# A change to a kernel

A Trainium2 kernel in Tile. Each change is traced through the code before it is run; then its result is given, and at the end why.

## The inputs

The reference program's inputs, by name, type and shape:

~~~text
x: float32 [4, 512, 512]
itok_BxS_13_99985: int32 [4, 512]
ctx_2048: float32 [4, 512, 512]
L0_ffn_norm_w: float32 [512]
L0_ffn_gate_w: float32 [32, 512]
L0_ffn_w13: float32 [32, 512, 512]
L0_ffn_w2: float32 [32, 256, 512]
L0_ffn_shared_gate_w: float32 [512, 256]
L0_ffn_shared_up_w: float32 [512, 256]
L0_ffn_shared_down_w: float32 [256, 512]
~~~

## The kernel

This version passes the check below. Parts that the changes do not touch are left out, as marked.

~~~python
import math
from contextlib import ExitStack, nullcontext
import concourse.bass as bass
import concourse.tile as tile
from concourse import mybir
from concourse._compat import with_exitstack
F32 = mybir.dt.float32
I32 = mybir.dt.int32
U32 = mybir.dt.uint32
AF = mybir.ActivationFunctionType
ALU = mybir.AluOpType
AX = mybir.AxisListType
PSUM = bass.MemoryType.PSUM
DRAM = bass.MemoryType.DRAM
P = 128
T = 2048
D = 512
DC = D // P
GT = 4
G = T // (GT * P)
EX = 4
NT = T // P
XB = NT + EX - 1
E = 32
K = 4
C = 512
CM = 256
MJ = CM // P
I = 256
IC = I // P
SQ = 32
NB = 4
XA, XWA = 6, 64
XZ, XWB = 18, 32
XPA, XPB = P // XWA, P // XWB
NXA = XA // XPA
NX = NXA + (XZ - XA) // XPB
LOW = ((26, 240), (29, 228))
SL = CM + XWA
NS = E * SL
RW = D + 2 * K + 1
FAR = 20000.0
PAD = NB * P
F16 = mybir.dt.float16
TOKENS_PER_EXPERT = 25000 // EX
LN_EPS = 1e-5
RMS_EPS = 1e-6
EXP_ZERO = -87.33654
# ... lines 49 to 64 left out
):
    nc = tc.nc
    const = ctx.enter_context(tc.tile_pool(name="const", bufs=1))
    dram = ctx.enter_context(tc.tile_pool(name="dram", bufs=1, space=DRAM))
    keep = ctx.enter_context(tc.tile_pool(name="keep", bufs=1))
    small = ctx.enter_context(tc.tile_pool(name="small", bufs=2))
    ps_t = ctx.enter_context(tc.tile_pool(name="ps_t", bufs=2, space=PSUM))
    ps_m = ctx.enter_context(tc.tile_pool(name="ps_m", bufs=3, space=PSUM))
    ps_o = ctx.enter_context(tc.tile_pool(name="ps_o", bufs=2, space=PSUM))
    ps_s = ctx.enter_context(tc.tile_pool(name="ps_s", bufs=1, space=PSUM))
    second = ctx.enter_context(ExitStack())
    mid = second.enter_context(tc.tile_pool(name="mid", bufs=2, side="right"))
    cols = second.enter_context(tc.tile_pool(name="cols", bufs=2, side="right"))
    first = ctx.enter_context(ExitStack())
    ctx_pool = first.enter_context(tc.tile_pool(name="ctx", bufs=1))
    xpool = first.enter_context(tc.tile_pool(name="xpool", bufs=2))
    h_dram = dram.tile([T, RW], F32, name="h_dram")
    s_dram = dram.tile([NS + T * K, RW], F32, name="s_dram")
    eo_last = dram.tile([E, D], F32, name="eo_last")
    tok_sb = const.tile([P, NT], I32, name="tok_sb")
    nc.sync.dma_start(tok_sb, tok)
    acc = keep.tile([P, NT, D], F32, name="acc")
    cT = ctx_pool.tile([P, EX, DC, D], F32, name="cT")
    def context(e):
        return nc.sync.dma_start(cT[:, e], ctxT[e].rearrange("(c p) f -> p c f", p=P))
    matrices = [context(e) for e in range(EX - 1)]
    gate_sb = const.tile([P, DC, E], F32, name="gate_sb")
    nw = const.tile([P, DC], F32, name="nw")
    nwq = const.tile([P, DC], F32, name="nwq")
    shw13 = keep.tile([P, DC, 2 * I], F32, name="shw13")
    shw2 = keep.tile([P, IC, D], F32, name="shw2")
    none = ctx_pool.tile([P, NB, RW], F32, name="none")
    def second_inputs(after_):
        for dst_, src in (
            (nw, norm_w),
            (nwq, norm_wq),
            (gate_sb, gateT.rearrange("(c p) e -> p c e", p=P)),
            (shw13[:, :, :I], sh_gate.rearrange("(c p) f -> p c f", p=P)),
            (shw13[:, :, I:], sh_up.rearrange("(c p) f -> p c f", p=P)),
            (shw2, sh_down.rearrange("(c p) d -> p c d", p=P)),
            (out[T:, :].rearrange("(p j) d -> p j d", j=NB), none[:, :, :D]),
        ):
            behind(nc.sync.dma_start(dst_, src), after_, mybir.DependencyClass.Sync)
    def const_iota(shape, pattern, name, base=0, channel=0):
        t = const.tile(shape, F32, name=name)
        nc.gpsimd.iota(t, pattern, base=base, channel_multiplier=channel, allow_small_or_imprecise_dtypes=True)
        return t
    iota_q = const_iota([P, P], [[1, P]], "iota_q")
    row_b = const_iota([P, XB], [[P, XB]], "row_b", channel=1)
    tok1 = const_iota([P, NT], [[1, NT]], "tok1", base=1, channel=NT)
    ones16 = const.tile([P, P], F16, name="ones16")
    nc.vector.memset(ones16, 1.0)
    tri16 = const.tile([P, P], F16, name="tri16")
    nc.vector.tensor_scalar(tri16, iota_q, row_b[:, 0:1], None, ALU.is_gt)
    iota16 = const.tile([P, P], F16, name="iota16")
    nc.vector.tensor_copy(iota16, iota_q)
    tok16 = const.tile([P, NT], F16, name="tok16")
    nc.vector.tensor_copy(tok16, tok1)
    ident = const.tile([P, P], F32, name="ident")
    at_hand = nc.vector.tensor_scalar(ident, iota_q, row_b[:, 0:1], None, ALU.is_equal)
    mhalf = const.tile([P, 2, GT], F32, name="mhalf")
    nc.vector.memset(mhalf, -0.5)
    early = const.tile([P, 1], F32, name="early")
    nc.scalar.activation(early, mhalf[:, 0, 0:1], AF.Silu)
    iota_e = const_iota([P, E], [[1, E]], "iota_e")
    spare = const_iota([P, NT, K], [[K * P, NT], [P, K]], "spare", base=NS, channel=1)
    nc.gpsimd.memset(none, 0.0)
    nc.gpsimd.iota(
        none[:, :, RW - 1 :], [[1, NB], [0, 1]], base=T, channel_multiplier=NB, allow_small_or_imprecise_dtypes=True
    )
    minus = const.tile([P, 2], F32, name="minus")
    nc.vector.memset(minus, -1.0)
    euler = const.tile([P, GT, K], F32, name="euler")
    nc.vector.memset(euler, math.e)
    def rank_rows(after_):
        rank_x = const_iota([P, NX], [[XPA, NX]], "rank_x")
        nc.gpsimd.iota(
            rank_x[:, NXA:], [[XPB, NX - NXA]], base=XA, channel_multiplier=0, allow_small_or_imprecise_dtypes=True
        )
        part = const.tile([P, 2], F32, name="part")
# ... lines 145 to 154 left out
    def split(s, pool, name, block=F32):
        shape = list(s.shape)
        si = pool.tile(shape, I32, tag="si" + name, name="si")
        nc.vector.tensor_copy(si, s)
        both = []
        for op, by, n, dtype in ((ALU.arith_shift_right, 7, "blk", block), (ALU.bitwise_and, P - 1, "row", F32)):
            vi = pool.tile(shape, I32, tag="vi" + n + name, name="vi")
            nc.vector.tensor_single_scalar(vi, si, by, op)
            v = pool.tile(shape, dtype, tag=n + name, name=f"{n}_{name}")
            nc.vector.tensor_copy(v, vi)
            both.append(v)
        return both
    def behind(ins, other, kind=mybir.DependencyClass.NoSync):
        tc.add_manual_dep(
            ins.ins,
            other.ins.name,
            mybir.DependencyInfo(kind, mybir.DependencyReason.DATA),
            reason="order",
        )
    def apart(ins, others, reason):
        for o in others:
            tc.declare_no_dep(ins.ins, o.ins, reason=reason)
    ge = ctx_pool.tile([P, EX + 1, NT], F16, name="ge")
# ... lines 178 to 183 left out
    xm = ctx_pool.tile([P, EX, NT], F16, name="xm")
# ... lines 185 to 187 left out
    pc_ = ps_s.tile([n, 1], F32, tag="sm", name="pc_")
    nc.tensor.matmul(pc_, xm_, ones16[:, 0:1], start=True, stop=True)
    cb = ctx_pool.tile([n, P], F16, name="cb")
    nc.vector.tensor_copy(cb, pc_.to_broadcast([n, P]))
    px = ps_o.tile([P, n], F32, tag="po", name="px")
    nc.tensor.matmul(px, tri16, xm_, start=True, stop=False)
    nc.tensor.matmul(px, cb, tri16[:n, :n], start=False, stop=True)
    pf = ps_m.tile([P, EX + 1], F32, tag="mm", name="pf")
    nc.tensor.matmul(pf, cb, tri16[:n, 0 : n + 1 : NT], start=True, stop=True)
    xv = ctx_pool.tile([P, EX, NT], F32, name="xv")
    nc.vector.tensor_tensor(xv, px.rearrange("p (e t) -> p e t", e=EX), xm, ALU.mult)
    xrow = const.tile([P, NT], F32, name="xrow")
    nc.vector.tensor_reduce(xrow, xv.rearrange("p e t -> p t e"), AX.X, ALU.add)
    xblk, xq = split(xrow, ctx_pool, "x", F16)
    xa = ctx_pool.tile([P, NT, P], F16, name="xa")
    xbt = ctx_pool.tile([P, NT, NT], F16, name="xbt")
    xb16 = ctx_pool.tile([P, NT, NT], F16, name="xb16")
    nc.vector.tensor_tensor(
        xbt,
        iota16[:, :NT].unsqueeze(1).to_broadcast([P, NT, NT]),
        xblk.unsqueeze(2).to_broadcast([P, NT, NT]),
        ALU.is_equal,
    )
    nc.vector.tensor_tensor(xb16, xbt, tok16.unsqueeze(2).to_broadcast([P, NT, NT]), ALU.mult)
    pi = ps_s.tile([P, NT], F32, tag="sm", name="pi")
    for i in range(NT):
        nc.vector.tensor_scalar(xa[:, i, :], iota16, xq[:, i : i + 1], None, ALU.is_equal)
        nc.tensor.matmul(pi, xa[:, i, :], xb16[:, i, :], start=(i == 0), stop=(i == NT - 1))
    xtok = const.tile([P, NT], I32, name="xtok")
    sorted_ = nc.vector.tensor_scalar(xtok, pi, -1.0, None, ALU.add)
    idle_ = ps_m.tile([P, GT * P], F32, tag="mm", name="idle_")
    def turn_over(n, after_):
        for q in range(n):
            ins = nc.tensor.matmul(
                idle_,
                xa[:, q, :],
                xa[:, 4 * (q % 4) : 4 * (q % 4) + 4, :].rearrange("p i t -> p (i t)"),
                start=True,
                stop=True,
            )
            behind(ins, after_, mybir.DependencyClass.Sync)
    turn_over(10, sorted_)
    fi = ctx_pool.tile([P, EX - 1], I32, name="fi")
    behind(nc.vector.tensor_scalar(fi, pf[:, 1:EX], float(T - 1), None, ALU.min), sorted_)
    nc.vector.tensor_single_scalar(fi, fi, 7, ALU.arith_shift_right)
    fe = ctx_pool.tile([P, EX - 1], F32, name="fe")
    nc.vector.tensor_tensor(fe, fi, iota_e[:, 1:EX], ALU.add)
    xb = ctx_pool.tile([P, XB, EX - 1], F32, name="xb")
    nc.vector.tensor_tensor(
        xb,
        iota_e[:, :XB].unsqueeze(2).to_broadcast([P, XB, EX - 1]),
        fe.unsqueeze(1).to_broadcast([P, XB, EX - 1]),
        ALU.is_ge,
    )
    be = ctx_pool.tile([P, XB], F32, name="be")
    nc.vector.tensor_reduce(be, xb, AX.X, ALU.add)
    be_i = ctx_pool.tile([P, XB], I32, name="be_i")
    nc.vector.tensor_copy(be_i, be)
    bl_i = ctx_pool.tile([P, XB], I32, name="bl_i")
    nc.vector.tensor_tensor(bl_i, iota_e[:, :XB], be, ALU.subtract)
    xs_ = ctx_pool.tile([P, EX + 1], F32, name="xs_")
    nc.vector.tensor_copy(xs_, pf)
    xw = ctx_pool.tile([P, XB], F32, name="xw")
    nc.vector.scalar_tensor_tensor(xw, be, -float(P), row_b, ALU.mult, ALU.add)
    valid = ctx_pool.tile([P, XB], F32, name="valid")
# ... lines 253 to 258 left out
    xmv = ctx_pool.tile([P, NT, 2], F32, name="xmv")
    xr = ctx_pool.tile([P, NT], F32, name="xr")
    loads, roots, powers, reads, adds_x, fronts = [], [], [], [], [], []
    on_pool = []
    def in_turn(ins):
        if on_pool:
            behind(ins, on_pool[-1])
        on_pool.append(ins)
    def x_block(j):
        ins = nc.gpsimd.indirect_dma_start(
            out=acc[:, j, :],
            out_offset=None,
            in_=x,
            in_offset=bass.IndirectOffsetOnAxis(ap=xtok[:, j : j + 1], axis=0),
        )
        apart(ins, reads + adds_x, "of blocks before")
        loads.append(ins)
        in_turn(ins)
    def x_moments(j):
        st = small.tile([P, nc.vector.BN_STATS_DIM], F32, tag="st", name=f"st_a{j}")
        ins = nc.vector.bn_stats(st, acc[:, j, :])
        nc.vector.bn_aggr(xmv[:, j, :], st)
        return ins
    def x_root(j, n=1):
        js = slice(j, j + n)
        ve = small.tile([P, GT], F32, tag="ve", name="ve")
        nc.vector.tensor_scalar(ve[:, :n], xmv[:, js, 1], LN_EPS, None, ALU.add)
        ins = nc.gpsimd.tensor_tensor(xr[:, js], ve[:, :n], mhalf[:, 0, :n], ALU.pow)
        apart(ins, powers, "of blocks before")
        roots.extend([ins] * n)
        in_turn(ins)
    def queued(after_):
        return tc.issue_after(after_.ins) if after_ is not None else nullcontext()
    downs, ups_, turned, turns, halves = [], [], [], [], []
    off = {}
    hn_, xT_, aT_, ups, made, held = {}, {}, {}, {}, {}, {}
    copies = []
    regs = {}
    def x_registers(b):
# ... lines 298 to 301 left out
        with queued(downs[-1] if downs else None):
            off[b] = nc.tensor.value_load(be_i[0:1, b : b + 1], min_val=0, max_val=min(b, EX - 1))
        with queued(adds_x[-1] if adds_x else halves[-1] if halves else None):
            dv = nc.vector.value_load(bl_i[0:1, b : b + 1], min_val=0, max_val=NT - 1)
# ... lines 306 to 310 left out
    def hold(b):
# ... lines 312 to 316 left out
        held[b] = ctx_pool.tile([P, DC, D], F32, tag="held", name=f"held{b}", bufs=2)
# ... lines 318 to 324 left out
    def x_norm(b):
# ... lines 326 to 328 left out
        rv = xpool.tile([P, 2], F32, tag="rv", name="rv", bufs=3)
# ... lines 330 to 335 left out
        hn_[b] = xpool.tile([P, D], F32, tag="hn", name="hn")
# ... lines 337 to 359 left out
    def turn_block(src, tag, name, eng, after_=None):
        t = xpool.tile([P, DC, P], F32, tag=tag, name=name)
        if eng is None:
            n, copies = DC // 2, []
            for h, copy in ((0, nc.scalar.copy), (n, nc.vector.tensor_copy)):
                tp = ps_t.tile([P, n, P], F32, tag="tp", name="tp")
# ... lines 366 to 371 left out
        tp = ps_t.tile([P, DC, P], F32, tag="tp", name="tp")
# ... lines 373 to 379 left out
    def up(b, fs, after_=None):
        if fs[0] == 0:
            ups[b] = ps_m.tile([P, DC, P], F32, tag="mm", name="pp")
# ... lines 383 to 395 left out
    def gate(b):
        s = xpool.tile([P, DC, P], F32, tag="s", name="s")
        nc.scalar.activation(s, ups[b], AF.Silu)
        aT_[b] = xpool.tile([P, DC, P], F32, tag="aT", name="aT")
        made[b] = nc.vector.tensor_tensor(aT_[b], s, ups[b], ALU.mult)
    def down(b):
        po = ps_o.tile([P, D], F32, tag="po", name="po")
# ... lines 403 to 422 left out
    def xattn():
        def fetched(*js):
            for j in js:
                x_block(j)
# ... lines 427 to 457 left out
        for b in range(XB):
            j = GT * (b // 2 + 1)
            if j < NT and b % 2 == 0:
                for i in range(j, j + GT):
                    st = x_moments(i)
                    if i == GT:
                        behind(st, made[0])
                x_root(j, GT)
                if j == GT:
# ... lines 467 to 469 left out
            if b + 3 < XB:
                x_norm(b + 3)
                if not b:
                    behind(powers[-1], made[0])
            if 0 < b < XB - 2:
                hold(b + 2)
# ... lines 476 to 498 left out
            for late_, what in ((3, spread), (4, number)):
                if j >= late_ and (j - late_) % GT == GT - 1:
                    if what is number:
                        count((j - late_) // GT)
                    what((j - late_) // GT)
    hs, h2T, tops = {}, {}, {}
    row_puts, out_puts, out_puts_l = [], [], []
    tails = []
    slot = const.tile([P, NT, K], I32, name="slot")
    before_ = [const.tile([P, E], F16, name=f"before{g}") for g in range(G + 1)]
    nc.vector.memset(before_[0], 0.0)
    mv2 = cols.tile([P, NT, 2], F32, name="mv2", bufs=1)
    rs = cols.tile([P, NT, 2], F32, name="rs", bufs=1)
    nb = cols.tile([P, NT, 2], F32, name="nb", bufs=1)
    r1 = cols.tile([P, NT], F32, name="r1", bufs=1)
    def settle(j):
        st = small.tile([P, nc.vector.BN_STATS_DIM], F32, tag="st", name=f"st_b{j}")
        nc.vector.bn_stats(st, acc[:, j, :])
        nc.vector.bn_aggr(mv2[:, j, :], st)
        v = mv2[:, j, 1:2]
        nc.vector.tensor_scalar(rs[:, j, 0:1], v, LN_EPS, None, ALU.add)
        nc.vector.scalar_tensor_tensor(rs[:, j, 1:2], rs[:, j, 0:1], RMS_EPS, v, ALU.mult, ALU.add)
        in_turn(nc.gpsimd.tensor_tensor(rs[:, j, :], rs[:, j, :], mhalf[:, 0, :2], ALU.pow))
    def norm(j):
        g, i = j // GT, j % GT
        if i == 0:
            hs[g] = cols.tile([P, GT, RW], F32, tag="h", name=f"h{g}", bufs=3)
        nc.vector.scalar_tensor_tensor(nb[:, j, :], rs[:, j, :], mv2[:, j, 0:1], minus, ALU.mult, ALU.mult)
        nc.vector.tensor_scalar(r1[:, j : j + 1], rs[:, j, 0:1], 1.0, None, ALU.add)
        for dst_, n, scale in ((hs[g][:, i, :D], 1, rs[:, j, 1:2]), (acc[:, j, :], 0, r1[:, j : j + 1])):
            ins = nc.scalar.activation(dst_, acc[:, j, :], AF.Identity, bias=nb[:, j, n : n + 1], scale=scale)
            apart(ins, adds_x[j + XB - NT + 1 :] + reads[j + XB - NT + 1 :], "of blocks that come later")
            fronts.append(ins)
    def turn_row(j, after_):
        g, i = j // GT, j % GT
        if i == 0:
            h2T[g] = cols.tile([P, DC, GT * P], F32, tag="h2T", name=f"h2T{g}", bufs=G)
        tp = ps_t.tile([P, DC, P], F32, tag="tp", name="tp")
        for c in range(DC):
            behind(nc.tensor.transpose(tp[:, c, :], hs[g][:, i, c * P : (c + 1) * P], ident), after_)
        rows = slice(i * P, (i + 1) * P)
        n = DC // 2
        nc.vector.tensor_tensor(
            h2T[g][:, :n, rows], tp[:, :n, :], nw[:, :n].unsqueeze(2).to_broadcast([P, n, P]), ALU.mult
        )
        for c in range(n, DC):
            nc.scalar.mul(h2T[g][:, c, rows], tp[:, c, :], nw[:, c : c + 1])
    def put_rows(table, index, src, puts, group):
        put = nc.gpsimd.indirect_dma_start(
            out=table,
            out_offset=bass.IndirectOffsetOnAxis(ap=index, axis=0),
            in_=src,
            in_offset=None,
        )
        if puts:
            tc.declare_no_dep(put.ins, group=group, reason="they write different rows")
        tc.add_to_no_dep_group(group, put.ins)
        puts.append(put)
        return put
    def route(g):
        pc = ps_t.tile([P, P], F32, tag="tp", name="pc")
        for c in range(DC):
            for i in range(GT):
                nc.tensor.matmul(
                    pc[i * E : (i + 1) * E, :],
                    gate_sb[:, c, :],
# ... lines 565 to 568 left out
        lT = tops[g] = mid.tile([P, P], F32, tag="lT", name=f"lT{g}")
        nc.scalar.copy(lT, pc)
    def choose(g, after_=None):
        lT = tops[g]
        pl = ps_s.tile([P, GT, E], F32, tag="sm", name="pl")
        ins = nc.tensor.transpose(pl.rearrange("p i e -> p (i e)"), lT, ident)
        if after_ is not None:
            behind(ins, after_)
        lg = mid.tile([P, GT, E], F32, tag="lg", name=f"lg{g}")
        nc.vector.tensor_copy(lg, pl)
        mx = mid.tile([P, GT], F32, tag="mx", name=f"mx{g}")
        nc.vector.tensor_reduce(mx, lg, AX.X, ALU.max)
        nc.vector.tensor_tensor(lg, lg, mx.unsqueeze(2).to_broadcast([P, GT, E]), ALU.subtract)
        nc.vector.tensor_scalar(lg, lg, EXP_ZERO, None, ALU.max)
        top = mid.tile([P, GT, 8], F32, tag="top", name=f"top{g}")
        idx = mid.tile([P, GT, 8], U32, tag="idx", name=f"idx{g}")
# ... lines 585 to 587 left out
        ex = mid.tile([P, GT, K], F32, tag="ex", name=f"ex{g}")
        if g < G - 1:
            nc.vector.memset(ex[:, :, 0:1], 1.0)
            nc.gpsimd.tensor_tensor(ex[:, :, 1:], euler[:, :, 1:], top[:, :, 1:K], ALU.pow)
        else:
            nc.scalar.activation(ex, top[:, :, 0:K], AF.Exp)
        tops[g] = idx, ex
    def spread(g):
        h = hs[g]
        idx, ex = tops[g]
        ef = h[:, :, D : D + K]
# ... lines 599 to 601 left out
        oh = mid.tile([P, GT, K, E], F32, tag="oh", name=f"oh{g}")
        nc.vector.tensor_tensor(
            oh,
            iota_e.unsqueeze(1).unsqueeze(1).to_broadcast([P, GT, K, E]),
            ef.unsqueeze(3).to_broadcast([P, GT, K, E]),
            ALU.is_equal,
        )
        mask = mid.tile([P, GT, E], F32, tag="mask", name=f"mask{g}")
# ... lines 610 to 612 left out
        own = mid.tile([P, E], F16, tag="own", name=f"own{g}")
# ... lines 614 to 616 left out
    def count(g):
        oh, mask, own, ex = tops[g]
        pn = ps_s.tile([P, E], F32, tag="sm", name="pn")
        for m, src, first_ in ((ones16, before_[g], True), (tri16, own, False)):
            behind(nc.tensor.matmul(pn, m, src, start=first_, stop=not first_), ups_[-1])
        tops[g] = oh, mask, pn, ex
    def number(g):
        oh, upto, pn, ex = tops[g]
        h = hs[g]
        ins = nc.vector.tensor_tensor(upto, upto, pn.unsqueeze(1).to_broadcast([P, GT, E]), ALU.add)
        if g < G - 1:
            behind(ins, adds_x[-1])
        nc.vector.tensor_tensor(oh, oh, upto.unsqueeze(2).to_broadcast([P, GT, K, E]), ALU.mult)
        at = mid.tile([P, GT, K], F32, tag="at", name=f"at{g}")
        nc.vector.tensor_reduce(at, oh, AX.X, ALU.add)
        has = mid.tile([P, GT, K], F32, tag="has", name=f"has{g}")
        nc.vector.tensor_scalar(has, at, float(SL), None, ALU.is_le)
        nc.vector.scalar_tensor_tensor(at, hs[g][:, :, D : D + K], float(SL), at, ALU.mult, ALU.add)
        js = slice(g * GT, (g + 1) * GT)
        nc.vector.scalar_tensor_tensor(at, at, -1.0, spare[:, js, :], ALU.add, ALU.subtract)
        nc.vector.tensor_tensor(at, at, has, ALU.mult)
        last_ = nc.vector.tensor_tensor(slot[:, js, :], at, spare[:, js, :], ALU.add)
        sm = mid.tile([P, GT], F32, tag="smx", name=f"smx{g}")
        behind(nc.vector.tensor_reduce(sm, ex, AX.X, ALU.add), last_)
        nc.vector.reciprocal(sm, sm)
        nc.vector.tensor_tensor(
            h[:, :, D + K : D + 2 * K], ex, sm.unsqueeze(2).to_broadcast([P, GT, K]), ALU.mult
        )
        behind(nc.vector.tensor_copy(h[:, :, RW - 1], xtok[:, g * GT : (g + 1) * GT]), last_)
        tails.append(
            lambda: nc.sync.dma_start(
                h_dram[g * GT * P : (g + 1) * GT * P, :].rearrange("(i p) w -> p i w", p=P), h
            )
        )
        if g != G - 2:
            while tails:
                tails.pop()()
    def scatter_one(j, k):
        g, i = j // GT, j % GT
        ins = put_rows(s_dram, slot[:, j, k : k + 1], hs[g][:, i, :], row_puts, "rows")
        behind(ins, on_pool[-1])
        return ins
    def scatter(j):
        for k in range(K):
            scatter_one(j, k)
    def base(j):
        return put_rows(out, xtok[:, j : j + 1], acc[:, j, :], out_puts, "base")
    to_put = []
    def step(product):
        if to_put:
            behind(to_put.pop(0)(), product, mybir.DependencyClass.Sync)
    def ranks():
        pn = ps_s.tile([P, E], F32, tag="sm", name="pn")
        nc.tensor.matmul(pn, ones16, before_[G], start=True, stop=True)
        n_e = slots.tile([P, E], F32, name="n_e")
        nc.vector.tensor_copy(n_e, pn)
        key = slots.tile([P, E], F32, name="key")
        nc.vector.scalar_tensor_tensor(key, n_e, float(E), iota_e, ALU.mult, ALU.subtract)
        grid = slots.tile([P, E, E], F32, tag="grid", name="grid")
        nc.vector.tensor_tensor(
            grid,
            key.unsqueeze(1).to_broadcast([P, E, E]),
            key.unsqueeze(2).to_broadcast([P, E, E]),
            ALU.is_gt,
        )
        rank = slots.tile([P, E], F32, name="rank")
        nc.vector.tensor_reduce(rank, grid, AX.X, ALU.add)
        def of(ranks_, n, name):
            pick = grid[:, :n, :]
            nc.vector.tensor_tensor(
                pick,
                ranks_.unsqueeze(2).to_broadcast([P, n, E]),
                rank.unsqueeze(1).to_broadcast([P, n, E]),
                ALU.is_equal,
            )
            nc.vector.tensor_tensor(pick, pick, iota_e.unsqueeze(1).to_broadcast([P, n, E]), ALU.mult)
            er = const.tile([P, n], F32, name=name)
            nc.vector.tensor_reduce(er, pick, AX.X, ALU.add)
            return er
        er = of(iota_e, E, "er")
        er_i = const.tile([P, E], I32, name="er_i")
        nc.vector.tensor_copy(er_i, er)
        er_x = of(rank_x, NX, "er_x")
        lim = slots.tile([P, E], F32, name="lim")
        more = slots.tile([P, E], F32, name="more")
# ... lines 702 to 710 left out
        over = slots.tile([P, 1], F32, name="over")
        nc.vector.tensor_reduce(over, lim, AX.X, ALU.add)
        over_i = const.tile([P, 1], I32, name="over_i")
        nc.vector.tensor_copy(over_i, over)
        return er, er_x, er_i, over_i
    HD = D // 2
    muls_s, adds_s = [], []
    def glu_up(xT, w13t, name):
        aT = cols.tile([P, IC, GT * P], F32, tag="aT", name=f"aT_{name}")
        for f in range(IC):
            pg = ps_m.tile([P, GT * P], F32, tag="mm", name="pg")
            pu = ps_m.tile([P, GT * P], F32, tag="mm", name="pu")
            for ps, fo in ((pg, f), (pu, IC + f)):
                for c in range(DC):
                    ins = nc.tensor.matmul(
                        ps, w13t[:, c, fo * P : (fo + 1) * P], xT[:, c, :], start=(c == 0), stop=(c == DC - 1)
                    )
# ... lines 728 to 731 left out
            s = mid.tile([P, GT * P], F32, tag="silu", name="s")
# ... lines 733 to 735 left out
    def glu_down(aT, w2t, i):
        po = ps_o.tile([P, D], F32, tag="po", name="po")
        for f in range(IC):
            ins = nc.tensor.matmul(
                po, aT[:, f, i * P : (i + 1) * P], w2t[:, f, :], start=(f == 0), stop=(f == IC - 1)
            )
        step(ins)
        return po
    def shared(g, aT):
        for i in range(GT):
            j = g * GT + i
            po = glu_down(aT, shw2, i)
            adds_s.append(nc.vector.tensor_tensor(acc[:, j, :], acc[:, j, :], po, ALU.add))
            to_put.append(lambda j=j: base(j))
    def blanks(after_):
        n = NS // (P * NB)
        ins = nc.sync.dma_start(
            s_dram[:NS, :].rearrange("(n p j) w -> p n (j w)", j=NB, p=P),
            none.rearrange("p j w -> p (j w)").unsqueeze(1).to_broadcast([P, n, NB * RW]),
        )
        behind(ins, after_, mybir.DependencyClass.Sync)
# ... lines 757 to 771 left out
    late = ctx.enter_context(tc.tile_pool(name="late", bufs=2))
    wts_a = ctx.enter_context(tc.tile_pool(name="wts_a", bufs=2))
    third = ctx.enter_context(ExitStack())
    slots = third.enter_context(tc.tile_pool(name="slots", bufs=1))
# ... lines 776 to 782 left out
    def weights(r, e=None):
# ... lines 784 to 786 left out
        a = wts.tile([P, DC, 2 * I], F32, tag="w13", name=f"w13_{r}")
        rows = w13[bass.ds(e, 1)].rearrange("o (p c) f -> p (o c) f", c=DC)
        for c in range(DC):
            load(a[:, c : c + 1], rows[:, c : c + 1])
        b = wts.tile([P, IC, D], F32, tag="w2", name=f"w2_{r}")
        rows = w2[bass.ds(e, 1)].rearrange("o (c p) d -> p (o c) d", p=P)
        for c in range(IC):
            load(b[:, c : c + 1], rows[:, c : c + 1])
        return a, b
    s_rows = s_dram[:NS, :].rearrange("(e s) w -> e s w", s=SL)
    on_sync = []
    def load(*args):
        on_sync.append(nc.sync.dma_start(*args))
    def expert(r):
        with queued(on_sync[-4] if len(on_sync) >= 4 else None):
            return nc.sync.value_load(er_i[0:1, r : r + 1], min_val=0, max_val=E - 1)
    def fetch_parts(z, rows):
        for q in range(P // SQ):
            load(
                z[q * SQ : (q + 1) * SQ, :, :],
                rows[:, :, q * P : (q + 1) * P].rearrange("o (r b) w -> b (o r) w", b=SQ),
            )
    def fetch(r):
        z = late.tile([P, CM // SQ, P], F32, tag="z", name=f"z_{r}", bufs=AHEAD + 1)
        of = late.tile([P, MJ, RW - D], F32, tag="of", name=f"of_{r}", bufs=AHEAD + 1)
        rows = s_rows[bass.ds(expert(r), 1), :CM, :]
        fetch_parts(z, rows)
        load(of, rows[:, :, D:].rearrange("o (j p) w -> p (o j) w", p=P))
        return z, of
    def fetch_x(rs_, name):
        m = P // len(rs_)
        z = late.tile([P, P // SQ, P], F32, tag="z_x", name=f"z_{name}", bufs=2)
        of = late.tile([P, 1, RW - D], F32, tag="of_x", name=f"of_{name}", bufs=2)
        num = late.tile([P, XPB], F32, tag="num_x", name=f"num_{name}", bufs=2)
        for i, r in enumerate(rs_):
            rows = s_rows[bass.ds(expert(r), 1), CM : CM + m, :]
            if m == SQ:
                load(z[:, i, :], rows[:, :, :D].rearrange("o s (q c) -> (o q) s c", c=P))
            else:
                fetch_parts(z[:, i * m // SQ : (i + 1) * m // SQ, :], rows)
            rows = rows.rearrange("o s w -> (o s) w")
            load(of[i * m : (i + 1) * m, 0, :], rows[:, D:])
            load(num[:m, i : i + 1], rows[:, RW - 1 :])
        return z, of, num
    def turn_parts(z, name, after_=None):
        n = z.shape[1] * SQ
        xT = late.tile([P, DC, n], F32, tag=f"xT{n}", name=f"xT_{name}", bufs=2)
        ins = nc.vector.transpose(
            xT.rearrange("p c (r b) -> p r c b", b=SQ), z.rearrange("p r (a c) -> p r c a", c=DC)
        )
        if after_ is not None:
            behind(ins, after_)
        h = 2 if n > P else DC
        ins = nc.vector.tensor_tensor(
            xT[:, :h, :], xT[:, :h, :], nwq[:, :h].unsqueeze(2).to_broadcast([P, h, n]), ALU.mult
        )
        for c in range(h, DC):
            nc.scalar.mul(xT[:, c, :], xT[:, c, :], nwq[:, c : c + 1])
        return xT, ins
    def tokens_of(num, to, last_):
        ins = nc.vector.tensor_copy(to, num)
        if last_ is not None:
            behind(ins, last_)
        return to
    def given(of, e, name, last_=None):
        n = of.shape[1]
        ws = last.tile([P, n, K], F32, tag=f"ws{n}", name=f"ws_{name}", bufs=2)
        ins = nc.vector.scalar_tensor_tensor(
            ws, of[:, :, :K], e, of[:, :, K : 2 * K], ALU.is_equal, ALU.mult
        )
        if last_ is not None:
            behind(ins, last_)
        wt = last.tile([P, n], F32, tag=f"wt{n}", name=f"wt_{name}", bufs=3)
        nc.vector.tensor_reduce(wt, ws, AX.X, ALU.add)
        return wt
    def turn(xg, name):
        xT = late.tile([P, DC, P], F32, tag=f"xT{P}", name=f"xT_{name}", bufs=2)
        tp = ps_t.tile([P, DC, P], F32, tag="tp", name="tp")
        for c in range(DC):
            nc.tensor.transpose(tp[:, c, :], xg[:, 0, c:D:DC], ident)
        nc.vector.tensor_tensor(xT, tp, nwq.unsqueeze(2).to_broadcast([P, DC, P]), ALU.mult)
        return xT
    adds = {}
    EO = 7
    def weighted(po, wt, name, tag, m=P):
        eo = last.tile([P, D], F32, tag=tag, name=f"eo_{name}", bufs=EO if tag == "eo" else 2)
        nc.scalar.mul(eo[:m, :], po[:m, :], wt[:m, :])
        return eo
    def push(eo, dst, group=None):
        put = nc.gpsimd.indirect_dma_start(
            out=out,
            out_offset=bass.IndirectOffsetOnAxis(ap=dst, axis=0),
# ... lines 879 to 884 left out
        if group is not None:
            if group in adds:
                tc.declare_no_dep(put.ins, group=group, reason="of one expert: other rows")
            tc.add_to_no_dep_group(group, put.ins)
            adds[group] = put
    def width(r):
        return min([CM] + [n for r_, n in LOW if r >= r_])
    def up_rank(xT, w13t, n, name, after_):
        pg = ps_m.tile([P, IC, CM], F32, tag="mm", name="pg")
        pu = [
            ps_m.tile([P, CM], F32, tag="mm", name="pu"),
            ps_t.tile([P, CM], F32, tag="tp", name="pu"),
        ]
        for ps, f in [(pg[:, f, :n], f) for f in range(IC)] + [(pu[f][:, :n], IC + f) for f in range(IC)]:
            for c in range(DC):
                last_up = nc.tensor.matmul(
                    ps, w13t[:, c, f * P : (f + 1) * P], xT[:, c, :n], start=(c == 0), stop=(c == DC - 1)
                )
        s = last.tile([P, IC, CM], F32, tag="silu", name="s", bufs=2)
        nc.scalar.activation(s[:, :, :n], pg[:, :, :n], AF.Silu)
        aT = last.tile([P, IC, CM], F32, tag="aTm", name=f"aT_{name}", bufs=2)
        for f in range(IC):
            ins = nc.vector.tensor_tensor(aT[:, f, :n], s[:, f, :n], pu[f][:, :n], ALU.mult)
            behind(ins, after_)
        if P < n < CM:
            nc.vector.memset(aT[:, :, n:], 0.0)
        return aT, ins, last_up
    def w2_sums(w2t, r):
        (b11, b12), (b21, b22) = [[w2t[:, f, j * HD : (j + 1) * HD] for j in range(2)] for f in range(IC)]
        t1, t2, t3, t4 = [last.tile([P, HD], F32, tag=f"t{i}", name=f"t{i}_r{r}") for i in range(1, 5)]
        for dst_, x_, y_ in ((t1, b12, b11), (t2, b22, t1), (t3, b22, b12), (t4, b21, t2)):
            nc.vector.tensor_tensor(dst_, x_, y_, ALU.subtract)
        return {1: b11, 2: b21, 3: b22, 4: t4, 5: t1, 6: t2, 7: t3}
    def down_rank_by_halves(aT, R, wt, to, r):
        (a11, a12), (a21, a22) = [[aT[:, f, i * P : (i + 1) * P] for f in range(IC)] for i in range(2)]
        s1, s2, s4 = [last.tile([P, P], F32, tag=f"s{i}", name=f"s{i}_r{r}") for i in (1, 2, 4)]
# ... lines 921 to 924 left out
        L = {1: a11, 2: a12, 3: s4, 4: a22, 5: s1, 6: s2, 7: a21}
        p12 = ps_o.tile([P, 2, HD], F32, tag="po", name="po")
        p5 = ps_o.tile([P, HD], F32, tag="po", name="po")
        eo = [last.tile([P, 2, HD], F32, tag="eo", name=f"eo_{r}_{j}", bufs=EO) for j in range(2)]
        def product(ps, i, first_):
            return nc.tensor.matmul(ps, L[i], R[i], start=first_, stop=True, skip_group_check=True)
        def put(i, j, ps):
            nc.scalar.mul(eo[i][:, j, :], ps, wt[:, i : i + 1])
        def add(i, j, ps):
            nc.vector.scalar_tensor_tensor(eo[i][:, j, :], ps, wt[:, i : i + 1], eo[i][:, j, :], ALU.mult, ALU.add)
# ... lines 935 to 952 left out
    def down_rank(aT, w2t, wt, to, n, r):
        for j in range(MJ):
            m = min(P, n - j * P)
            po = ps_o.tile([P, D], F32, tag="po", name="po")
            for f in range(IC):
                nc.tensor.matmul(
                    po[:m, :], aT[:, f, j * P : j * P + m], w2t[:, f, :], start=(f == 0), stop=(f == IC - 1)
                )
            eo = weighted(po, wt[:, j : j + 1], f"{r}_{j}", "eo", m)
            push(eo[:m, :], to[:m, j : j + 1], f"rank{r}")
    def up_block(xT, ws, name, after_=None):
        m = P // len(ws)
        pp = ps_m.tile([P, 2 * I], F32, tag="mm", name="pp_x")
        for c in range(DC):
            for i, (w13t, _) in reversed(list(enumerate(ws))):
                rr = slice(i * m, (i + 1) * m)
                ins = nc.tensor.matmul(pp[rr, :], xT[:, c, rr], w13t[:, c, :], start=(c == 0), stop=(c == DC - 1))
                if after_ is not None:
                    behind(ins, after_)
                after_ = ins
        s = last.tile([P, I], F32, tag="silu_x", name="s_x", bufs=1)
        nc.scalar.activation(s, pp[:, :I], AF.Silu)
        a = last.tile([P, I], F32, tag="a_x", name=f"a_{name}", bufs=1)
        nc.vector.tensor_tensor(a, s, pp[:, I:], ALU.mult)
        return a
    def turn_block_act(a, name):
        tp = ps_s.tile([P, IC, P], F32, tag="sm", name="tp_x")
        for f in range(IC):
            nc.tensor.transpose(tp[:, f, :], a[:, f * P : (f + 1) * P], ident)
        aT = last.tile([P, IC, P], F32, tag="aTx", name=f"aT_{name}", bufs=1)
        nc.vector.tensor_copy(aT, tp)
        return aT
    def down_block(aT, ws, after_=None):
        m = P // len(ws)
        po = ps_o.tile([P, D], F32, tag="po", name="po")
        for f in range(IC):
            for i, (_, w2t) in enumerate(ws):
                rr = slice(i * m, (i + 1) * m)
                ins = nc.tensor.matmul(po[rr, :], aT[:, f, rr], w2t[:, f, :], start=(f == 0), stop=(f == IC - 1))
                if after_ is not None:
                    behind(ins, after_)
                after_ = ins
        return po
    before = {}
# ... lines 997 to 1001 left out
        before[rs_[0]] = (n, rs_)
    def block_in(r):
        return fetch_x(before[r][1], f"x{before[r][0]}")
    def block_turned(r, rows, after_, first_=None):
        n, rs_ = before[r]
        z, of, num = rows
        xT, _ = turn_parts(z, f"x{n}", first_)
        w = given(of, er_x[:, n : n + 1], f"x{n}", after_)
        m, k = P // len(rs_), len(rs_)
        return xT, w, tokens_of(num[:m, :k], to_x[:m, n, :k], after_)
    def block_up(r, turned_, after_):
        n, rs_ = before[r]
        xT, w, to = turned_
        ws = [wt[q] for q in rs_]
        return n, rs_, ws, up_block(xT, ws, f"x{n}", after_), w, to
    AHEAD, WAHEAD = 3, 5
    wt = [weights(0), weights(1)]
    got = {0: fetch(0)}
    rows_x = {0: block_in(0)}
    got[1] = fetch(1)
    third.close()
    second.close()
    wts_b = ctx.enter_context(tc.tile_pool(name="wts_b", bufs=4))
    last = ctx.enter_context(tc.tile_pool(name="last", bufs=1))
    to_all = last.tile([P, E, MJ], I32, name="to_all")
    to_x = last.tile([P, NX, XPB], I32, name="to_x")
    part = {}
    for r in range(2, AHEAD):
        got[r] = fetch(r)
        if r in before:
            rows_x[r] = block_in(r)
# ... lines 1033 to 1036 left out
    turned_x = block_turned(0, rows_x.pop(0), None, muls_s[-1])
    xT, next_ = turn_parts(got[0][0], "0", adds_s[-GT])
    for r in range(E):
        if r + AHEAD < E:
            got[r + AHEAD] = fetch(r + AHEAD)
        if r + AHEAD in before:
            rows_x[r + AHEAD] = block_in(r + AHEAD)
        for q in ahead[r]:
            if q < E:
# ... lines 1046 to 1048 left out
        if r + 1 < E:
            xT_next, next_ = turn_parts(got[r + 1][0], f"{r + 1}")
        R = w2_sums(wt[r][1], r) if r < E - 1 else None
        aT, made, last_up = up_rank(xT, wt[r][0], width(r), f"r{r}", next_)
        pend = block_up(r, turned_x, last_up) if r in before else None
        wr = given(got[r][1], er[:, r : r + 1], f"{r}", made)
        to = tokens_of(got[r][1][:, :, RW - D - 1], to_all[:, r, :], made)
        if r + 1 in before:
            turned_x = block_turned(r + 1, rows_x.pop(r + 1), made)
        if R is not None:
            last_up = down_rank_by_halves(aT, R, wr, to, r)
        else:
            down_rank(aT, wt[r][1], wr, to, width(r), r)
        if pend:
            n, rs_, ws, a, xw, tox = pend
# ... lines 1064 to 1072 left out
    slots = ctx.enter_context(tc.tile_pool(name="slots_l", bufs=1))
    with tc.If(need > 0):
        for j in range(NT):
            put_rows(out, xtok[:, j : j + 1], acc[:, j, :], out_puts_l, "base again")
        xrow_i = slots.tile([P, NT], I32, name="xrow_i")
        nc.vector.tensor_copy(xrow_i, xrow)
        ids = slots.tile([P, NT, K], F32, name="ids")
        lost = slots.tile([P, NT, K], F32, name="lost")
        upto = slots.tile([P, NT, E], F32, name="upto")
        def masked(q):
            oh = slots.tile([P, GT, K, E], F32, tag="oh", name=f"oh_l{q}", bufs=2)
            nc.vector.tensor_tensor(
                oh,
                iota_e.unsqueeze(1).unsqueeze(1).to_broadcast([P, GT, K, E]),
                ids[:, q * GT : (q + 1) * GT, :].unsqueeze(3).to_broadcast([P, GT, K, E]),
                ALU.is_equal,
            )
            return oh
        def gathered(table, index, width, tag, name):
            pool = late if tag == "xg_x" else last
            rows = pool.tile([P, 1, width], F32, tag=tag, name=name, bufs=2 if tag == "xg_x" else EO)
            nc.gpsimd.indirect_dma_start(
                out=rows[:, 0, :],
                out_offset=None,
                in_=table,
                in_offset=bass.IndirectOffsetOnAxis(ap=index, axis=0),
            )
            return rows
        for t in range(NT):
            rows = gathered(h_dram, xrow_i[:, t : t + 1], RW, "xg_x", f"h_l{t}")
            nc.vector.tensor_copy(ids[:, t, :], rows[:, 0, D : D + K])
            nc.vector.tensor_copy(lost[:, t, :], rows[:, 0, D + K : D + 2 * K])
        for q in range(NT // GT):
            nc.vector.tensor_reduce(
# ... lines 1107 to 1110 left out
        tri = slots.tile([P, P], F32, name="tri")
        nc.vector.tensor_copy(tri, tri16)
        pn = ps_s.tile([P, E], F32, tag="sm", name="pn_l")
        nc.tensor.matmul(pn, tri, upto[:, NT - 1, :], start=True, stop=True)
        nc.vector.tensor_tensor(upto, upto, pn.unsqueeze(1).to_broadcast([P, NT, E]), ALU.add)
        at = slots.tile([P, NT, K], F32, name="at_l")
        for q in range(NT // GT):
            oh, js = masked(q), slice(q * GT, (q + 1) * GT)
            nc.vector.tensor_tensor(oh, oh, upto[:, js, :].unsqueeze(2).to_broadcast([P, GT, K, E]), ALU.mult)
            nc.vector.tensor_reduce(at[:, js, :], oh, AX.X, ALU.add)
        past = slots.tile([P, NT, K], F32, name="past")
# ... lines 1122 to 1128 left out
        iota_b = slots.tile([P, n], F32, name="iota_b")
        nc.gpsimd.iota(iota_b, [[1, n]], base=0, channel_multiplier=0, allow_small_or_imprecise_dtypes=True)
        tok1 = slots.tile([P, NT], F32, name="tok1_l")
        nc.gpsimd.iota(tok1, [[1, NT]], base=1, channel_multiplier=NT, allow_small_or_imprecise_dtypes=True)
        xrow1 = slots.tile([P, NT], F32, name="xrow1")
        nc.vector.tensor_scalar(xrow1, xrow, 1.0, None, ALU.add)
        nums = []
        for which, val in (("row", xrow1), ("tok", tok1)):
            pt = ps_s.tile([P, n], F32, tag="sm", name="pt")
            for t in range(NT):
                a = slots.tile([P, K, P], F16, tag="a_one", name="a_one")
                b = slots.tile([P, K, n], F16, tag="b_one", name="b_one")
# ... lines 1141 to 1149 left out
            num = slots.tile([P, n], F32, name=f"num_{which}")
            nc.vector.tensor_copy(num, pt)
            nums.append(num)
        src = slots.tile([P, n], I32, name="src_l")
        nc.vector.tensor_scalar(src, nums[0], -1.0, 0.0, ALU.add, ALU.max)
        pad = slots.tile([P, n], F32, name="pad_l")
        nc.vector.tensor_scalar(pad, nums[1], 0.0, None, ALU.is_equal)
        pad_row = slots.tile([P, 1], F32, name="pad_row")
        nc.vector.tensor_scalar(pad_row, row_b[:, 0:1], float(T + 1), None, ALU.add)
        nc.vector.scalar_tensor_tensor(pad, pad, pad_row, nums[1], ALU.mult, ALU.add)
        dst = slots.tile([P, n], I32, name="dst_l")
        nc.vector.tensor_scalar(dst, pad, -1.0, None, ALU.add)
        NL = C // P
        for e in range(E):
            w = weights(e, e)
            for b in range(e * NL, (e + 1) * NL):
# ... lines 1166 to 1169 left out
                if b % NL == NL - 1:
                    tail = last.tile([P, D], F32, tag="eo", name=f"last{e}", bufs=EO)
# ... lines 1172 to 1174 left out
        ids_i = slots.tile([P, NT, K], I32, name="ids_i")
        nc.vector.tensor_copy(ids_i, ids)
        out_i = out[:T, :].rearrange("(p i) d -> p i d", i=NT)
        for t in range(NT):
            o = last.tile([P, D], F32, tag="eo", name=f"o{t}", bufs=EO)
# ... lines 1180 to 1184 left out
def kernel(**inputs):
# ... lines 1186 to 1188 left out
    def given(name):
        return np.asarray(inputs[name])
# ... lines 1191 to 1207 left out
    args = [
        nc.dram_tensor(n, a.shape, mybir.dt.from_np(a.dtype), kind="ExternalInput").ap() for n, a in arrays.items()
    ]
    out = nc.dram_tensor("out", (T + PAD, D), F32, kind="ExternalOutput").ap()
# ... lines 1212 to 1216 left out
~~~

## The check

Each version is built for the chip and then run in the instruction-level simulator with its race detector on. The run must end, and the outputs must be finite and agree with the reference within bounds. A version can fail by a data race, a semaphore race, a deadlock, NaN or inf, wrong values, a read of memory that it has not written, or a refusal by the build. The simulator fills memory that was never written with NaN and refuses most reads of bytes that still belong to an earlier tile. Tile gives a tile its slot at its first write; tiles of one tag take their slots in the order in which the code first writes them, while other ready work may be reordered; a deadlock over slots is found when the kernel is built. The race detector takes semaphore waits and drains, with what follows from them, as order. Queue order serves between TensorE's matmuls and transposes, except in the row-tile case below; on another engine it does not order a compute instruction's write after an earlier compute instruction's read, whatever the distance. It also counts as data races, when nothing orders them, two engines on one PSUM bank and 32-partition quadrant, reads included; two matmuls from different row tiles of one tiling mode into one bank and quadrant; and two Pool instructions in which different Q7 cores both read or both write the same 16 partitions, the cores being counted from each operand's start partition. A wait on an engine's compute instruction covers its earlier compute instructions. Most reads of SBUF or PSUM bytes last written under another tensor's name are refused, padding included.

## Change 1, to the kernel above

~~~diff
--- before.py
+++ after.py
@@ -38,7 +38,8 @@
 LOW = ((26, 240), (29, 228))
 SL = CM + XWA
 NS = E * SL
-RW = D + 2 * K + 1
+RU = D + 2 * K + 1
+RW = -(-RU // 64) * 64
 FAR = 20000.0
 PAD = NB * P
 F16 = mybir.dt.float16
@@ -130,7 +131,7 @@
     spare = const_iota([P, NT, K], [[K * P, NT], [P, K]], "spare", base=NS, channel=1)
     nc.gpsimd.memset(none, 0.0)
     nc.gpsimd.iota(
-        none[:, :, RW - 1 :], [[1, NB], [0, 1]], base=T, channel_multiplier=NB, allow_small_or_imprecise_dtypes=True
+        none[:, :, RU - 1 : RU], [[1, NB], [0, 1]], base=T, channel_multiplier=NB, allow_small_or_imprecise_dtypes=True
     )
     minus = const.tile([P, 2], F32, name="minus")
     nc.vector.memset(minus, -1.0)
@@ -201,18 +202,17 @@
     xblk, xq = split(xrow, ctx_pool, "x", F16)
     xa = ctx_pool.tile([P, NT, P], F16, name="xa")
     xbt = ctx_pool.tile([P, NT, NT], F16, name="xbt")
-    xb16 = ctx_pool.tile([P, NT, NT], F16, name="xb16")
     nc.vector.tensor_tensor(
         xbt,
         iota16[:, :NT].unsqueeze(1).to_broadcast([P, NT, NT]),
         xblk.unsqueeze(2).to_broadcast([P, NT, NT]),
         ALU.is_equal,
     )
-    nc.vector.tensor_tensor(xb16, xbt, tok16.unsqueeze(2).to_broadcast([P, NT, NT]), ALU.mult)
+    nc.vector.tensor_tensor(xbt, xbt, tok16.unsqueeze(2).to_broadcast([P, NT, NT]), ALU.mult)
     pi = ps_s.tile([P, NT], F32, tag="sm", name="pi")
     for i in range(NT):
         nc.vector.tensor_scalar(xa[:, i, :], iota16, xq[:, i : i + 1], None, ALU.is_equal)
-        nc.tensor.matmul(pi, xa[:, i, :], xb16[:, i, :], start=(i == 0), stop=(i == NT - 1))
+        nc.tensor.matmul(pi, xa[:, i, :], xbt[:, i, :], start=(i == 0), stop=(i == NT - 1))
     xtok = const.tile([P, NT], I32, name="xtok")
     sorted_ = nc.vector.tensor_scalar(xtok, pi, -1.0, None, ALU.add)
     idle_ = ps_m.tile([P, GT * P], F32, tag="mm", name="idle_")
@@ -523,6 +523,7 @@
         g, i = j // GT, j % GT
         if i == 0:
             hs[g] = cols.tile([P, GT, RW], F32, tag="h", name=f"h{g}", bufs=3)
+            in_turn(nc.gpsimd.memset(hs[g][:, :, RU:], 0.0))
         nc.vector.scalar_tensor_tensor(nb[:, j, :], rs[:, j, :], mv2[:, j, 0:1], minus, ALU.mult, ALU.mult)
         nc.vector.tensor_scalar(r1[:, j : j + 1], rs[:, j, 0:1], 1.0, None, ALU.add)
         for dst_, n, scale in ((hs[g][:, i, :D], 1, rs[:, j, 1:2]), (acc[:, j, :], 0, r1[:, j : j + 1])):
@@ -642,7 +643,7 @@
         nc.vector.tensor_tensor(
             h[:, :, D + K : D + 2 * K], ex, sm.unsqueeze(2).to_broadcast([P, GT, K]), ALU.mult
         )
-        behind(nc.vector.tensor_copy(h[:, :, RW - 1], xtok[:, g * GT : (g + 1) * GT]), last_)
+        behind(nc.vector.tensor_copy(h[:, :, RU - 1], xtok[:, g * GT : (g + 1) * GT]), last_)
         tails.append(
             lambda: nc.sync.dma_start(
                 h_dram[g * GT * P : (g + 1) * GT * P, :].rearrange("(i p) w -> p i w", p=P), h
@@ -808,15 +809,15 @@
             )
     def fetch(r):
         z = late.tile([P, CM // SQ, P], F32, tag="z", name=f"z_{r}", bufs=AHEAD + 1)
-        of = late.tile([P, MJ, RW - D], F32, tag="of", name=f"of_{r}", bufs=AHEAD + 1)
+        of = late.tile([P, MJ, RU - D], F32, tag="of", name=f"of_{r}", bufs=AHEAD + 1)
         rows = s_rows[bass.ds(expert(r), 1), :CM, :]
         fetch_parts(z, rows)
-        load(of, rows[:, :, D:].rearrange("o (j p) w -> p (o j) w", p=P))
+        load(of, rows[:, :, D:RU].rearrange("o (j p) w -> p (o j) w", p=P))
         return z, of
     def fetch_x(rs_, name):
         m = P // len(rs_)
         z = late.tile([P, P // SQ, P], F32, tag="z_x", name=f"z_{name}", bufs=2)
-        of = late.tile([P, 1, RW - D], F32, tag="of_x", name=f"of_{name}", bufs=2)
+        of = late.tile([P, 1, RU - D], F32, tag="of_x", name=f"of_{name}", bufs=2)
         num = late.tile([P, XPB], F32, tag="num_x", name=f"num_{name}", bufs=2)
         for i, r in enumerate(rs_):
             rows = s_rows[bass.ds(expert(r), 1), CM : CM + m, :]
@@ -825,8 +826,8 @@
             else:
                 fetch_parts(z[:, i * m // SQ : (i + 1) * m // SQ, :], rows)
             rows = rows.rearrange("o s w -> (o s) w")
-            load(of[i * m : (i + 1) * m, 0, :], rows[:, D:])
-            load(num[:m, i : i + 1], rows[:, RW - 1 :])
+            load(of[i * m : (i + 1) * m, 0, :], rows[:, D:RU])
+            load(num[:m, i : i + 1], rows[:, RU - 1 : RU])
         return z, of, num
     def turn_parts(z, name, after_=None):
         n = z.shape[1] * SQ
@@ -1052,7 +1053,7 @@
         aT, made, last_up = up_rank(xT, wt[r][0], width(r), f"r{r}", next_)
         pend = block_up(r, turned_x, last_up) if r in before else None
         wr = given(got[r][1], er[:, r : r + 1], f"{r}", made)
-        to = tokens_of(got[r][1][:, :, RW - D - 1], to_all[:, r, :], made)
+        to = tokens_of(got[r][1][:, :, RU - D - 1], to_all[:, r, :], made)
         if r + 1 in before:
             turned_x = block_turned(r + 1, rows_x.pop(r + 1), made)
         if R is not None:
~~~

### Trace

1. The diff, hunk by hunk.
- Constants: `RU` = 512 + 8 + 1 = 521; `RW` = 9 × 64 = 576. Every buffer shaped by `RW` widens: `h_dram`, `s_dram`, `none` (pool `ctx`), `hs[g]` (tag "h", bufs 3), the `xg_x` tile of `gathered`.
- Iota on `none`: column 520 alone.
- `xb16` removed; `xbt` multiplied in place and fed to the `pi` matmuls.
- `norm`: new GpSimd memset of `hs[g][:, :, 521:576]`, chained by `in_turn`.
- `number`: token copy to column 520.
- `fetch`, `fetch_x`: `of` sized `RU - D` = 9; sources `D:RU` and `RU - 1 : RU`.
- Main loop: token index `RU - D - 1` = 8.

2. Do the column indices still agree? `ef` sits at 512:516, the weights at 516:520, the token at 520, as before. `of` holds columns 512..520, so `of[:, :, :K]`, `of[:, :, K : 2 * K]` and index 8 pick the same fields. `num[:m, i : i + 1]` receives one column. The iota output is [128, 4, 1], matching `[[1, NB], [0, 1]]`. `fetch_parts` reads `q * P : (q + 1) * P` for q = 0..3, at most column 511. Every printed `RW` that remains means a whole row.

3. Is the padding written before a whole-row read?
- `none`: `nc.gpsimd.memset(none, 0.0)` covers all 576 columns; `blanks` copies `NB * RW` = 2304 elements per partition, n = 10240 / 512 = 20 times, 9216 bytes per run.
- `hs[g]`: read whole by `scatter_one` (`hs[g][:, i, :]`) and by the `h_dram` store. Columns 0:512 come from the activation in `norm`, 512:521 from `spread` and `number`, 521:576 from the new memset under the tile's own name, for all four i.
- `h_dram`: filled whole by those stores; `gathered(..., RW, "xg_x", ...)` reads 576 written columns.
- The write of `ef` lies in the left-out lines of `spread`; its range is unchanged.
No unwritten byte enters a row.

4. In-place `xbt`. `nc.vector.tensor_tensor(xbt, xbt, tok16...)` has output identical to its first input, [128, 16, 16] fp16. Tile tracks the read after the `is_equal` write and the matmuls' read after the multiply. The removed tile carried no manual edge. Both inputs start at partition 0. Would another reader need the unmultiplied `xbt`? No printed line reads it again; the values reaching `pi` are those `xb16` held.

5. Legality of the memset. GpSimd, SBUF, fp32, 128 partitions from 0, pattern [128, 4, 55] at byte 521 × 4 = 2084, a multiple of 4. Each Q7 core serves its own 16 partitions, as in its Pool neighbours (the `pow` in `settle` on `rs[:, j, :]`, and `x_root`), which touch other tiles. The writes by ScalarE and VectorE to the same tile cover disjoint columns. The scatter DMAs that read the padding are ordinary readers of the tile, so Tile puts a wait on the memset; `put_rows` drops dependencies only inside the group "rows", whose members are the puts.

6. Slot timing: can the memset close a cycle? The memset is now the first write of `hs[g]`, so it takes the slot. G = 2048 / 512 = 4 tiles share 3 slots.
- g = 0, 1, 2 (j = 0, 4, 8): free slots 0, 1, 2.
- g = 3 (j = 12): needs the slot of `hs[0]`, released after `turn_row(0..3)`, `number(0)`, the `h_dram` store and the 16 scatters of rows j = 0..3.
Before the change, the ScalarE activation of `norm(12)` waited for that release; now a Pool instruction in the `on_pool` chain does.

7. What must precede the release? In `number(0)`, `g != G - 2` holds, so the store is issued at once on Sync. The printed loop runs `spread` at (j − 3) % 4 = 3, so j = 6 for g = 0, and `number(0)` at j = 7. `scatter_one` does `behind(ins, on_pool[-1])` but does not append itself, so a scatter follows the last chain member traced before it, and later chain members are not tied behind it. A cycle needs a scatter of group 0 traced after `norm(12)`. Such a scatter reads `hs[0]` and would follow `on_pool[-1]`, now the memset of `hs[3]` or something behind it, while that memset waits for the scatter.

8. Testing that against the old code. If `norm(12)` were traced before a scatter of group 0, the old chain held only `pow` and `x_block` members; `settle(13)` needs `acc[:, 13]` moments, not `hs[3]`, so the old code could have survived that order. The passing version therefore does not exclude it. The calls of `norm` and `scatter` are in the left-out lines 476 to 498 and 757 to 771 of `xattn` and after. What is printed: `number(0)` runs at loop index 7, `number(1)` at 11, `number(2)` at 15; group 0's slots are ready five indices before 12. `spread(g)` at index 4g + 6, for g = 0, 1, 2, needs `hs[g]`, created at `norm(4g)`. No printed line puts a group-0 scatter after `norm(12)`; the cycle is possible, not shown.

9. Space in SBUF, per partition.
- `hs`: 4 × 521 × 4 = 8336 → 8448 when padded to 128; new 4 × 576 × 4 = 9216; growth 768 to 880 per slot, 2304 to 2640 for three.
- `none`: the same, 768 to 880.
- `xb16`: 16 × 16 × 2 = 512 freed.
- Early phase net: about 2.5 to 3.0 KiB.
- `xg_x`: 2084 → 2304, two slots, up to 440 bytes in `late`; `of` unchanged.

10. How near is the early phase to about 208 KiB? Printed large tiles: `acc` 32768, `shw13` 8192, `shw2` 4096, `cT` 32768, `held` 2 × 8192, `none` 9216, `xa` 4096, `xpool` (`hn`, `s`, `aT` and a turned block, 2 × 2048 each) 16384, `h` 27648, `h2T` 4 × 8192 = 32768, `cols` `aT` 2 × 4096 = 8192, `oh` 2 × 2048, `silu` 2 × 2048. Sum: 200704 = 196 KiB. `mid` adds `lT`, `lg`, `mask` at 1024 each, 3072; `const` adds `iota_q`, `ident`, `gate_sb` 512 each, three fp16 squares 256 each, `spare` and `slot` 256 each, 2816; `xbt` 512, `xv` 256. Total 207360 = 202.5 KiB, against about 212,800. The roughly 5,400 bytes left must hold some fifty small tiles and whatever the left-out lines allocate, so the total cannot be closed. The freed `xb16` helps by 512 only. The pool `late` grows by at most 440 bytes.

11. DMA shapes. A row is 2304 bytes; DRAM tiles grow to 2048 × 576 and (10240 + 8192) × 576 floats. `fetch` reads 36-byte runs as before, `num` one element per row. Indices are row numbers on axis 0, independent of the pitch. `out` is still fed by `none[:, :, :D]`.

12. Weighing. No certain fault appears in the printed lines. Two possible ones are met at build: SBUF overflow from about 3 KiB growth in a nearly full early phase, and a slot cycle through the memset of `hs[3]`; both depend on left-out lines. The riskiest new access is the whole-row read of `hs[g]` columns 521:576, closed by `in_turn(nc.gpsimd.memset(hs[g][:, :, RU:], 0.0))`. The forecast is a pass, with lack of space the first alternative.

Verdict before the run: it passes the check (chance of passing: 62 in 100).

### Result

The version passed the check. It also gave the right result on a Trainium2 chip.

## Why change 1 passed

A near version read memory that it had not written, or went out of bounds:

~~~text
RuntimeError: Attempt to read data for sbuf tensor h0_934 (id: 128) accessed memory that's partially uninitialized
~~~

From that version to this one:

~~~diff
--- before.py
+++ after.py
@@ -524,4 +524,5 @@
         if i == 0:
             hs[g] = cols.tile([P, GT, RW], F32, tag="h", name=f"h{g}", bufs=3)
+            in_turn(nc.gpsimd.memset(hs[g][:, :, RU:], 0.0))
         nc.vector.scalar_tensor_tensor(nb[:, j, :], rs[:, j, :], mv2[:, j, 0:1], minus, ALU.mult, ALU.mult)
         nc.vector.tensor_scalar(r1[:, j : j + 1], rs[:, j, 0:1], 1.0, None, ALU.add)
~~~

The change widens each row from `RU` = 521 to `RW` = 576 floats, so 55 columns per row have no natural writer. The exposed place is `hs[g]`. `norm` writes `:D`, columns 512:521 are filled in `spread` and `number`, and two DMAs read whole rows: `scatter_one` with `hs[g][:, i, :]` and the `h_dram` store of `h`.

The deciding rule is the check's and shows in the message: most reads that cover unwritten bytes are refused, these DMAs' included, even if nothing uses them later. `in_turn(nc.gpsimd.memset(hs[g][:, :, RU:], 0.0))` writes columns 521:576 of all four rows under the tile's own name, and Tile orders the readers behind it.

The near version lacks only that line. Its message names `h0_934`, the tile `h{g}` for g = 0, as "partially uninitialized", which fits 521 of 576 columns written. The message does not name the reader; it is likely the first scatter or the `h_dram` store. The same whole-row reads stand in the original kernel, where `RW` was 521 and every column had a writer.

`none` needs no new line, since `nc.gpsimd.memset(none, 0.0)` covers its full width. No printed line computes on the padding: `fetch` and `fetch_x` stop at `RU`, and the rows that the printed `gathered` call takes from `h_dram` are used at 512:520. The near version on a chip: not run.

The trace in hindsight. The forecast was right. Step 3 decided it: it listed the whole-row readers of `hs[g]` and closed columns 521:576 with the memset, the line whose absence fails the near version.

The result settles both open doubts: the build found room in SBUF (steps 9 and 10; the partial sum 207360 recounts) and no slot cycle through the memset of `hs[3]` (steps 6 to 8).

Step 8 rested on left-out calls of `norm` and `scatter`; "five indices before 12" assumed that the printed loop index is the one `norm` takes. Step 10 assumed all listed tiles live together, and "some fifty small tiles" was a guess. Step 3 took the write of `ef` from left-out lines.

To carry over. When a row is padded to a wider pitch, list every DMA that moves the whole row and find, for each source tile, the line that writes the new columns under that tile's name before the first such read.
